# A change to a kernel

A Trainium2 kernel in raw Bass. Each change is traced through the code before it is run; then its result is given, and at the end why.

## The inputs

From the reference program:

~~~python
kernel_name = 'mk_adj_preln_d2_adj_r2_c76716'
_drawn_inputs = setup_inputs
def setup_inputs(seed: int=0):
    np.random.seed(seed)
    _w = jnp.asarray
    def _rec_inputs():
        import jax
        import jax.numpy as jnp
        _gk = jax.random.key(seed)
        x = -0.000929 + 1 * jax.random.normal(jax.random.fold_in(_gk, 1), (4096, 128), jnp.float32)
        _a = jax.random.bernoulli(jax.random.fold_in(_gk, 2), 0.00195312, (4096, 4096))
        _a = jnp.logical_or(_a, jnp.swapaxes(_a, -1, -2))
        _a = jnp.logical_or(_a, jnp.eye(4096, dtype=bool))
        adj = _a.astype(jnp.int32)
        return (x, adj)
    x, adj = _rec_inputs()
    def _L0_gnn_setup():
        import jax, jax.numpy as jnp
        import numpy as np
        from jax import lax
        N = 4096
        D = 128
        CHUNK = 128
        key = jax.random.key(seed)
        k1, k2 = jax.random.split(key)
        x = jax.random.normal(k1, (N, D), dtype=jnp.float32)
        adj = jax.random.randint(k2, (N, N), 0, 2, dtype=jnp.int32)
        return {'x': x, 'adj': adj}
    _L0_gnn_all = _L0_gnn_setup()
    _L0_gnn_in = {k: v for k, v in _L0_gnn_all.items() if k in ()}
    del _L0_gnn_all
    def _L1_gnn_setup():
        import jax, jax.numpy as jnp
        import numpy as np
        N = 4096
        D_IN = 128
        D_OUT = 128
        ALPHA = 0.2
        NEG = -9000000000000000.0
        key = jax.random.key(seed)
        k1, k2, k3, k4 = jax.random.split(key, 4)
        input = jax.random.normal(k1, (N, D_IN), dtype=jnp.float32)
        adj = jax.random.randint(k2, (N, N), 0, 2, dtype=jnp.int32)
        lim_w = 1.414 * np.sqrt(6.0 / (D_IN + D_OUT))
        W = jax.random.uniform(k3, (D_IN, D_OUT), jnp.float32, -lim_w, lim_w)
        lim_a = 1.414 * np.sqrt(6.0 / (2 * D_OUT + 1))
        a = jax.random.uniform(k4, (2 * D_OUT, 1), jnp.float32, -lim_a, lim_a)
        return {'input': input, 'adj': adj, 'W': W, 'a': a}
    _L1_gnn_all = _L1_gnn_setup()
    _L1_gnn_in = {k: v for k, v in _L1_gnn_all.items() if k in ('W', 'a')}
    del _L1_gnn_all
    return {'x': x, 'adj': adj, 'L1_gnn_W': _L1_gnn_in['W'], 'L1_gnn_a': _L1_gnn_in['a']}
def setup_inputs(seed=0):
    import zlib
    import numpy as np
    out = dict(_drawn_inputs(seed))
    spreads = {}
    factors = {}
    for name, (base, spread) in spreads.items():
        noise = np.random.default_rng([zlib.crc32(name.encode()), seed]).standard_normal(out[name].shape)
        drawn = base * np.exp(spread * noise) if base else spread * noise
        out[name] = jnp.asarray(drawn.astype(out[name].dtype))
    for name, factor in factors.items():
        out[name] = (out[name] * factor).astype(out[name].dtype)
    return out
~~~

## The kernel

This version passes the check below. Parts that the changes do not touch are left out, as marked.

~~~python
import math
import concourse.bass as bass
from concourse import mybir
from contextlib import ExitStack
F32, F16, I32, U16 = mybir.dt.float32, mybir.dt.float16, mybir.dt.int32, mybir.dt.uint16
ALU, ACT, AX = mybir.AluOpType, mybir.ActivationFunctionType, mybir.AxisListType
P = 128
N = 4096
D = 128
C = N // P
TI = 512
TILES = N // TI
ROWS = TI // P
PAIR = 2
STEPS = C // PAIR
UNIT = 4
UNITS = STEPS // UNIT
UCOLS = UNIT * PAIR * P
W = PAIR * TI
MARK = 1024.0
HSCALE = 4096.0
QUAD = 4
SUBSETS = 1 << QUAD
GROUPS = C // QUAD
WORDS = GROUPS * P
SLOTS = 8
FETCHES = 6
NG = 4
MID = 64.5
EPS = 1e-5
FAR = 2.0 ** 93
ALPHA = 0.2
TINY = 1e-18
STEEP_LOG = 32.0
STEEP = math.exp(STEEP_LOG)
def gnn_two_layers(nc, x, adj, w, a, out):
    ctx = ExitStack()
    with ctx:
        def sb(name, shape, dt, at=None):
            return (at or ctx).enter_context(nc.sbuf_tensor(name, shape, dt))
# ... lines 41 to 45 left out
        edge_units = nc.dram_tensor("edge_units", (TILES * UNITS * P, UNIT * W), F16).ap()
        subset_max = nc.dram_tensor("subset_max", (SUBSETS * WORDS, D), F32).ap()
        w_in, x1_in = ctx.enter_context(nc.semaphore("w_in")), ctx.enter_context(nc.semaphore("x1_in"))
# ... lines 49 to 51 left out
        with ExitStack() as maxima:
# ... lines 53 to 55 left out
            with ExitStack() as layer0:
# ... lines 57 to 60 left out
                layers(nc, adj, x_rows, w, a, edge_units, subset_max, out_rows, w_sb, a12, w_in, x1, x1_in, h_hi, h_lo, ident_h, ident32, order_w, bit_w, word,
                       best, left, found)
def wait_apart(eng, sem, value, passed):
    eng.wait_ge(sem, value)
    eng.sem_inc(passed, 1)
def layers(nc, adj, x_rows, w, a, edge_units, subset_max, out_rows, w_sb, a12, w_in, hs, x1_in, h_hi, h_lo, ident_h, ident32, order_w, bit_w, word,
           best, left, found):
    ctx = ExitStack()
    with ctx:
        sb = lambda name, shape, dt: ctx.enter_context(nc.sbuf_tensor(name, shape, dt))
        ps = lambda name, shape, dt: ctx.enter_context(nc.psum_tensor(name, shape, dt))
        sem = lambda name: ctx.enter_context(nc.semaphore(name))
        PAIRS = TILES * STEPS
        LAG = 6
        RESTS = 6
        KEEP = 2
        KEPT = 3
        STAGES = 4
        LOADS = PAIRS // KEEP
        AHEAD = 4
        KCOLS = KEEP * PAIR * P
        stage = sb("stage", [P, STAGES, ROWS, KCOLS], I32)
        ones_h = sb("ones_h", [P, P], F16)
        edge_t = sb("edge_t", [P, KEPT * KEEP, W], F16)
        depth = sb("depth", [P, 4, W], F16)
        first = sb("first", [P, 4, W], F16)
        second = sb("second", [P, 4, W], F16)
        rest = sb("rest", [P, RESTS, W], F16)
        acc = sb("acc", [P, 2, W], F32)
        keys = sb("keys", [P, 2, ROWS, WORDS], F32)
        tops = sb("tops", [P, C, SLOTS], I32)
        neg = sb("neg", [P, 1], F32)
        mid = sb("mid", [P, 1], F32)
        ones = sb("ones", [P, P], F32)
        over = sb("over", [P, 2], F32)
        std_eps = sb("std_eps", [P, C + 2], F32)
        curves_sb = sb("curves_sb", [P, 2 * C + 7], F32)
        redo_flag = sb("redo_flag", [1, 1], I32)
        pick_ps = [ps(f"pick_ps{i}", [P, W], F32) for i in range(2)]
        order_ps = ps("order_ps", [P, W], F32)
        late_ps = ps("late_ps", [P, W], F32)
        flip_ps, key_ps = late_ps[:, 0:TI].bitcast(F16), late_ps[:, TI:W]
        HALF = C // 2
        EIGHTH = C // 8
        QUARTER = C // 4
        xs = best.rearrange("p (c d) -> p c d", d=D)
        lent = found.rearrange("p n s d -> p (n s d)")
        word_i = lent[:, 0:WORDS].bitcast(I32).rearrange("p (g w) -> p g w", g=GROUPS)
        diff_i, diff = lent[:, WORDS:WORDS + P].bitcast(I32), lent[:, WORDS + P:WORDS + 2 * P]
        x_stats = lent[:, WORDS + 2 * P:WORDS + 2 * P + 6 * C].rearrange("p (c s) -> p c s", s=6)
        x_mom = lent[:, WORDS + 4 * P:WORDS + 4 * P + 2 * C].rearrange("p (c s) -> p c s", s=2)
        x_std, x_rstd, x_eps = lent[:, WORDS + 5 * P:WORDS + 5 * P + C], lent[:, WORDS + 6 * P:WORDS + 6 * P + C], lent[:, WORDS + 7 * P:WORDS + 7 * P + 1]
        x_in = [sem(f"x_in{i}") for i in range(4)]
        iotas, x_var, x_root, x_step = sem("iotas"), sem("x_var"), sem("x_root"), sem("x_step")
        hs_ready, hi_ready, lo_ready = sem("hs_ready"), sem("hi_ready"), sem("lo_ready")
        lo_first = sem("lo_first")
        landed = [sem(f"landed{i}") for i in range(STAGES)]
        kept = [sem(f"kept{i}") for i in range(KEPT)]
        consts_made = sem("consts_made")
        flipped, edge_ready, ordered = sem("flipped"), sem("edge_ready"), sem("ordered")
        first_ready, depth_ready, second_ready, rest_ready = sem("first_ready"), sem("depth_ready"), sem("second_ready"), sem("rest_ready")
        picked, raised = sem("picked"), sem("raised")
        digested, keyed, folded = sem("digested"), sem("keyed"), sem("folded")
        topped, halved, reduced = sem("topped"), sem("halved"), sem("reduced")
        gathered = [[sem(f"gathered{i}_{k}") for k in range(2)] for i in range(NG)]
        chained, cleared = sem("subset_joined"), sem("subset_cleared")
        saved = [sem(f"saved{i}") for i in range(4)]
        saved_one = sem("saved_one")
        over_ready = sem("over_ready")
        again_go, again_in, again_sel, again_pick, again_max = (sem("again_" + e) for e in ("go", "in", "sel", "pick", "max"))
        apart_pe, apart_dve, apart_sp = (sem("apart_" + e) for e in ("pe", "dve", "sp"))
        anew_x, anew_rows, anew_mom, anew_std, anew_scaled, anew_h, anew_col, anew_moved, anew_step = (
            sem("anew_" + e) for e in ("x", "rows", "mom", "std", "scaled", "h", "col", "moved", "step"))
        CHAINS = ((3, 1, 2), (7, 3, 4), (15, 7, 8), (11, 3, 8), (5, 1, 4), (13, 5, 8), (6, 2, 4), (14, 6, 8), (9, 1, 8), (10, 2, 8), (12, 4, 8))
        SINGLES = {1: 0, 2: 1, 4: 2, 8: 3}
        subset_rows = subset_max.rearrange("(m p g) d -> m p g d", p=P, g=GROUPS)
        one_of = lambda b: hs.rearrange("p (g b) d -> p b g d", b=QUAD)[:, b, :, :]
        spare = lambda i: keys[:, 1, i, :].rearrange("p (g d) -> p g d", d=D)
        slot_of = {m: i % 4 for i, (m, _, _) in enumerate(CHAINS)}
        many_of = lambda m: one_of(SINGLES[m]) if m in SINGLES else spare(slot_of[m])
        GR = C // ROWS
        LAST = GR - 1
        PARTS = ((0, 1), (1, 2), (2, 4), (4, 6), (6, LAST), (LAST, GR))
        TRIO = 3
        ORDER = [(q, c) for lo, hi in ((0, 2),) + PARTS[2:] for q in range(TRIO) for c in range(lo * ROWS, hi * ROWS)]
        ORDER += [(q, c) for q in range(TRIO, TILES) for c in range(C)]
        PLACE = {at: n for n, at in enumerate(ORDER)}
        ENDS = [PLACE[q, C - 1] for q in range(TILES)]
        LOADED = list(dict.fromkeys(q * UNITS + c // (UNIT * PAIR) for q, c in ORDER))
        UNIT_AT = {m: k for k, m in enumerate(LOADED)}
        UNIT_END = [max(n for n, (q, c) in enumerate(ORDER) if q * UNITS + c // (UNIT * PAIR) == m) for m in LOADED]
        HALVED = (PAIRS - 1 - STEPS - 2 - LAG) // QUAD + 1
        EDGES = 4
        WEIGHTS = 6
        ALL = TILES * C
        PER = UNIT * PAIR
# ... lines 157 to 166 left out
        def carve(cols):
            marks[0] += cols
            return room[:, marks[0] - cols:marks[0]]
# ... lines 170 to 178 left out
        APART = TI // 2
        THIRD = 136
# ... lines 181 to 215 left out
        with nc.Block() as block:
            @block.sync
            def _(sp):
                def load(n):
                    q, u = n // (STEPS // KEEP), n % (STEPS // KEEP)
                    sp.dma_start(stage[:, n % STAGES, :, :],
                                 adj[q * TI:(q + 1) * TI, u * KCOLS:(u + 1) * KCOLS].rearrange("(r p) j -> p r j", p=P)).then_inc(landed[n % STAGES], 16)
                def keep(n):
                    at, m = n % KEPT * KEEP, n * KEEP // UNIT
                    to = n * KEEP % UNIT * W
                    sp.wait_ge(edge_ready, (n + 1) * KEEP)
                    sp.dma_start(edge_units[m * P:(m + 1) * P, to:to + KEEP * W],
                                 edge_t[:, at:at + KEEP, :].rearrange("p s n -> p (s n)")).then_inc(kept[n % KEPT], 16)
# ... lines 229 to 246 left out
                for m in range(EDGES):
                    sp.wait_ge(flipped, (LOADS - STAGES + m + 1) * KEEP)
                    at = LOADED[m]
                    sp.dma_start(units[:, m, :], edge_units[at * P:(at + 1) * P, :]).then_inc(edge_in[m], 16)
# ... lines 251 to 262 left out
                with sp.If(redo > 0):
                    sp.dma_start(hs[:, :, :], x_rows).then_inc(anew_x, 16)
                    with sp.Fori(0, TILES) as q:
                        with sp.Fori(0, UNITS) as u:
                            with sp.Fori(0, UNIT * PAIR) as k:
                                wait_apart(sp, again_go, (q * UNITS + u) * (UNIT * PAIR) + k + 1, apart_sp)
                                sp.dma_start(edge_t[:, 0, 0:TI], edge_units[bass.ds((q * UNITS + u) * P, P), bass.ds(k * TI, TI)]).then_inc(again_in, 16)
                    with sp.Fori(0, C) as r:
                        wait_apart(sp, redo_go, r + 1, passed_sp)
# ... lines 272 to 277 left out
            def _(pool):
                pool.iota(diff_i, pattern=[[1, P]], base=0, channel_multiplier=-1).then_inc(iotas, 1)
                pool.iota(word_i, pattern=[[1, GROUPS], [GROUPS, P]], base=0, channel_multiplier=0).then_inc(iotas, 1)
                pool.wait_ge(hs_ready, 4)
                for i in range(2, 8):
                    pool.wait_ge(hi_ready, i // 2 + 1)
                    part = slice(i * EIGHTH, (i + 1) * EIGHTH)
                    nc.gpsimd.tensor_tensor(h_lo[:, part, :], hs[:, part, :], h_hi[:, part, :], ALU.subtract).then_inc(lo_ready, 1)
                pool.wait_ge(hs_ready, 4)
                for m, b in SINGLES.items():
                    nc.gpsimd.dma_start(subset_rows[m], one_of(b)).then_inc(saved_one, 16)
                for i, (m, part, bit) in enumerate(CHAINS):
                    pool.wait_ge(chained, i + 1)
                    nc.gpsimd.dma_start(subset_rows[m], spare(i % 4)).then_inc(saved[i % 4], 16)
                pool.wait_ge(saved[3], 32)
                nc.gpsimd.memset(spare(3), 0.0).then_inc(cleared, 1)
                pool.wait_ge(cleared, 1)
                nc.gpsimd.dma_start(subset_rows[0], spare(3)).then_inc(saved[3], 16)
                pool.wait_ge(saved_one, 64)
                for i in range(4):
                    pool.wait_ge(saved[i], 48)
                for n in range(C):
                    if n == LAST * ROWS - 2:
                        pool.wait_ge(folded, LAST)
                        pool.wait_ge(w_in, 48)
                        nc.gpsimd.tensor_scalar(a_wide[:, D:2 * D], ones[:, :], a12[:, 0:1], None, ALU.mult).then_inc(wide_made, 1)
                        nc.gpsimd.tensor_scalar(a_wide[:, 0:D], ones[:, :], a12[:, 1:2], None, ALU.mult).then_inc(wide_made, 1)
                    pool.wait_ge(topped, n + 1)
                    if n >= NG:
                        pool.wait_ge(reduced, n - NG + 1)
                    for s in range(FETCHES):
                        if n < LAST * ROWS - 1:
                            pool.wait_ge(raised, 2 * (STEPS + 2 + QUAD * n) + 4 + s)
                        else:
                            b, t = (n, s - 2) if s >= 2 else (n - 1, FETCHES + s - 2)
                            pool.wait_ge(gathered[b % NG][t % 2], 16 * (FETCHES // 2 * (b // NG) + t // 2 + 1))
                        nc.gpsimd.indirect_dma_start(found[:, n % NG, s, :], None, subset_max,
                                                     bass.IndirectOffsetOnAxis(tops[:, n, s:s + 1], 0)).then_inc(gathered[n % NG][s % 2], 16)
                def cut(q):
                    if q >= 2:
                        pool.wait_ge(stored[q % 2], 16 * (q // 2))
                    pool.wait_ge(normed, (q + 1) * ROWS)
                    al, ll = att[:, q % 2, :, :], low[:, q % 2, :, :]
                    nc.gpsimd.tensor_scalar(ll, al, 0.0, None, ALU.min).then_inc(low_made, 1)
                    nc.gpsimd.tensor_scalar(al, al, 0.0, -1.0, ALU.max, ALU.add).then_inc(kept_made, 1)
                    pool.wait_ge(kept_made, q + 1)
                    nc.gpsimd.tensor_tensor(al, al, x1[:, q * ROWS:(q + 1) * ROWS, :], ALU.add).then_inc(summed_up, 1)
                    pool.wait_ge(summed_up, q + 1)
                    pool.wait_ge(low_exp, q + 1)
                    nc.gpsimd.tensor_tensor(ll, ll, al, ALU.add).then_inc(finished, 1)
                    pool.wait_ge(finished, q + 1)
                    nc.gpsimd.dma_start(out_rows[:, q * ROWS:(q + 1) * ROWS, :], ll).then_inc(stored[q % 2], 16)
                for q in range(TILES - 1):
                    cut(q)
            @block.scalar
            def _(act):
                def edges(g):
                    act.wait_ge(flipped, g + 1)
                    n = g // KEEP
                    if g % KEEP == 0 and n >= KEPT:
                        act.wait_ge(kept[n % KEPT], 16 * (n // KEPT))
                    nc.scalar.activation(edge_t[:, g % (KEPT * KEEP), :], flip_ps[:, :].bitcast(U16), ACT.Sign).then_inc(edge_ready, 1)
                def select(g):
                    act.wait_ge(ordered, g + 1)
                    if g >= 4:
                        act.wait_ge(picked, 2 * g - 7)
                        act.wait_ge(second_ready, g // 2 - 1)
                        act.wait_ge(rest_ready, g // 2 - 1)
                    nc.scalar.activation(first[:, g % 4, :], order_ps[:, :], ACT.Relu, scale=-1.0, bias=neg[:, :]).then_inc(first_ready, 1)
                    nc.scalar.activation(depth[:, g % 4, :], order_ps[:, :], ACT.Abs, bias=mid[:, :]).then_inc(depth_ready, 1)
                def key(n):
                    q, g = n // GROUPS, n % GROUPS
                    if n == GROUPS:
                        for i in range(4):
                            act.wait_ge(saved[i], 48)
                    if g == 0 and q >= 2:
                        act.wait_ge(topped, ROWS * (q - 1))
                    act.wait_ge(digested, 2 * n + 2)
                    nc.scalar.activation(keys[:, q % 2, :, g * P:(g + 1) * P], key_ps[:, :].rearrange("p (r w) -> p r w", w=P), ACT.Copy).then_inc(keyed, 1)
                def spread(i):
                    half = slice(i * HALF, (i + 1) * HALF)
                    act.wait_ge(x_var, i + 1)
                    nc.scalar.activation(x_std[:, half], x_mom[:, half, 1], ACT.Sqrt, bias=x_eps).then_inc(x_root, 1)
                def high(i):
                    part = slice(i * QUARTER, (i + 1) * QUARTER)
                    act.wait_ge(hs_ready, i + 1)
                    nc.scalar.activation(h_hi[:, part, :], hs[:, part, :], ACT.Copy).then_inc(hi_ready, 1)
                def move(g):
                    act.wait_ge(col_put, g + 1)
                    nc.scalar.activation(group(h_t, g), col_ps(g)[:, :], ACT.Copy).then_inc(col_took, 1)
                def root(i):
                    lo, hi = PARTS[i]
                    act.wait_ge(mom_made, i + 1)
                    nc.scalar.activation(std[:, lo * ROWS:hi * ROWS], mom[:, lo * ROWS:hi * ROWS, 1], ACT.Sqrt, bias=eps[:, :]).then_inc(std_made, 1)
                def normalise(i):
                    lo, hi = PARTS[i]
                    act.wait_ge(scaled, i + 1)
                    for g in range(lo, hi):
                        for c in range(g * ROWS, (g + 1) * ROWS):
                            nc.scalar.activation(h[:, c, :], x1[:, c, :], ACT.Relu, scale=rstd[:, c:c + 1], bias=shift[:, c:c + 1]).then_inc(h_made, 1)
                        if g > lo:
                            move(g - 1)
# ... lines 380 to 385 left out
                select(0)
                high(1)
                edges(2)
                select(1)
                edges(3)
                select(2)
                high(2)
                high(3)
                for g in range(PAIRS):
                    if g % 2 == 0 and g >= 4:
                        key(g // 2 - 2)
                    if g + 3 < PAIRS:
                        select(g + 3)
                    if g + AHEAD < PAIRS:
                        edges(g + AHEAD)
                    if g == PAIRS - 4:
                        act.wait_ge(small_put, 1)
                        nc.scalar.activation(w_t[:, :], wt_ps, ACT.Copy).then_inc(small_took, 1)
                    if g == PAIRS - 3:
                        act.wait_ge(small_put, 2)
                        nc.scalar.activation(w_sb[:, D:D + 1], wa_ps[:, 0:1], ACT.Copy).then_inc(small_took, 1)
                        nc.scalar.activation(wa[:, :], wa_ps, ACT.Copy).then_inc(small_took, 1)
                    if g == PAIRS - 2:
                        root(0)
# ... lines 410 to 414 left out
                def curve(g):
                    act.wait_ge(wh_put, g + 1)
                    nc.scalar.activation(slope[:, g * ROWS:(g + 1) * ROWS], t_of(g), ACT.Exp, scale=1.0 - ALPHA, bias=shifts[:, 0:1])
                    nc.scalar.activation(gain[:, g * ROWS:(g + 1) * ROWS], t_of(g), ACT.Exp, scale=ALPHA, bias=shifts[:, 1:2]).then_inc(curves, 1)
                    nc.scalar.activation(wh[:, g * ROWS:(g + 1) * ROWS, D], t_of(g), ACT.Exp, scale=ALPHA, bias=shifts[:, 1:2]).then_inc(wh_last, 1)
                def bound(q):
                    if q >= 4:
                        act.wait_ge(made, ENDS[q - 4] + 1)
                    act.wait_ge(source_put, q + 1)
                    nc.scalar.activation(limit[:, q % 4, :], source_ps(q)[:, :], ACT.Exp, scale=ALPHA - 1.0, bias=shifts[:, 0:1]).then_inc(limited, 1)
                def gather_wh(g):
                    act.wait_ge(curves, g + 1)
                    for c in range(g * ROWS, (g + 1) * ROWS):
                        nc.scalar.activation(wh[:, c, 0:D], wh_of(g, c % ROWS), ACT.Copy, scale=gain[:, c:c + 1]).then_inc(wh_made, 1)
                def norm(q):
                    act.wait_ge(rden_made, q + 1)
                    if q >= 2:
                        act.wait_ge(finished, q - 1)
                    for b in range(ROWS):
                        r = q * ROWS + b
                        nc.scalar.activation(att[:, q % 2, b, :], out_ps(q, b)[:, 0:D], ACT.Copy, scale=rden[:, r:r + 1]).then_inc(normed, 1)
                    if q == TILES - 1:
                        act.wait_ge(last_low, 1)
                    else:
                        act.wait_ge(low_made, q + 1)
                    nc.scalar.activation(low[:, q % 2, :, :], low[:, q % 2, :, :], ACT.Exp).then_inc(low_exp, 1)
# ... lines 441 to 469 left out
                with act.If(redo > 0):
                    act.wait_ge(anew_mom, 1)
                    nc.scalar.activation(std, mom[:, :, 1], ACT.Sqrt, bias=eps[:, :]).then_inc(anew_std, 1)
                    act.wait_ge(anew_scaled, 1)
                    for c in range(C):
                        nc.scalar.activation(h[:, c, :], x1[:, c, :], ACT.Relu, scale=rstd[:, c:c + 1], bias=shift[:, c:c + 1]).then_inc(anew_h, 1)
                    for g in range(GR):
                        act.wait_ge(anew_col, g + 1)
                        nc.scalar.activation(group(h_t, g), banks[g][:, :], ACT.Copy).then_inc(anew_moved, 1)
                    for g in range(GR):
                        act.wait_ge(redo_put, 10 + g)
                        nc.scalar.activation(wh[:, g * ROWS:(g + 1) * ROWS, 0:D], banks[g][:, :].rearrange("p (c d) -> p c d", d=D), ACT.Copy).then_inc(redo_wh, 1)
                    with act.Fori(0, C) as r:
                        wait_apart(act, redo_shift, r + 1, passed_act)
                        nc.scalar.activation(score, score, ACT.Exp, bias=top[:, 1:2]).then_inc(redo_exp, 1)
                        wait_apart(act, redo_low, r + 1, passed_act)
                        nc.scalar.activation(low[:, 0, 0, :], low[:, 0, 0, :], ACT.Exp).then_inc(redo_lexp, 1)
                act.end_ifs()
            @block.tensor
            def _(pe):
                def flip(g):
# ... lines 491 to 495 left out
                    if g >= 1:
                        pe.wait_ge(edge_ready, g)
                    for c in range(PAIR):
                        for r in range(ROWS):
# ... lines 500 to 503 left out
                def rank(g):
                    pe.wait_ge(edge_ready, g + 1)
                    if g >= 1:
                        pe.wait_ge(depth_ready, g)
                    for c in range(PAIR):
                        last = nc.tensor.matmul(order_ps[:, c * TI:(c + 1) * TI], order_w[:, :], edge_t[:, g % (KEPT * KEEP), c * TI:(c + 1) * TI],
                                                start=True, stop=True)
                    last.then_inc(ordered, 1)
                def pick(g, k):
                    p = g % STEPS
                    if k == 0:
                        pe.wait_ge(first_ready, g + 1)
                        if g < STEPS // 4:
                            pe.wait_ge(lo_first, 1)
                        elif g < STEPS:
                            pe.wait_ge(lo_ready, g * PAIR // EIGHTH - 1)
                    else:
                        pe.wait_ge(second_ready, g // 2 + 1)
                    if g >= 1:
                        pe.wait_ge(raised, 2 * (g - 1) + k + 1)
                    s = first[:, g % 4, :] if k == 0 else second[:, g % 4, :]
                    for c in range(PAIR):
                        for part, half_h in enumerate((h_hi, h_lo)):
                            last = nc.tensor.matmul(pick_ps[k][:, c * TI:(c + 1) * TI], half_h[:, p * PAIR + c, :],
                                                    s[:, c * TI:(c + 1) * TI], start=part == 0, stop=part == 1)
                    last.then_inc(picked, 1)
                def digest(n, half):
                    if half == 0:
                        pe.wait_ge(rest_ready, n + 1)
                        if n >= 1:
                            pe.wait_ge(keyed, n)
                        nc.tensor.matmul(key_ps[:, :], ones_h[0:1, :], word[0:1, n % GROUPS:n % GROUPS + 1, :].broadcast_to((1, ROWS, P)), start=True, stop=False)
                    for r in range(half * ROWS // 2, (half + 1) * ROWS // 2):
                        for b in range(QUAD):
                            g, c = 2 * n + b // PAIR, b % PAIR
                            last = nc.tensor.matmul(key_ps[:, r * P:(r + 1) * P], rest[:, g % RESTS, c * TI + r * P:c * TI + (r + 1) * P],
                                                    bit_w[:, b, :], start=False, stop=r == ROWS - 1 and b == QUAD - 1)
                    last.then_inc(digested, 1)
                def rows(g):
                    if g == 0:
                        pe.wait_ge(depth_ready, PAIRS)
                        pe.wait_ge(folded, 2)
                    elif g == 2:
                        pe.wait_ge(folded, 4)
                        pe.wait_ge(raised, 2 * PAIRS - 1)
                    elif g == 4:
                        pe.wait_ge(col_took, 4)
                    elif g == 5:
                        pe.wait_ge(limited, 3)
                    elif g == 6:
                        pe.wait_ge(col_took, 5)
                    elif g == LAST:
                        pe.wait_ge(folded, TILES)
                        pe.wait_ge(joined, LAST)
                    for c in range(ROWS):
# ... lines 559 to 568 left out
                        pe.wait_ge(joined, 6)
                    else:
                        pe.wait_ge(col_took, g)
                    pe.wait_ge(h_made, (g + 1) * ROWS)
                    for c in range(ROWS):
                        last = nc.tensor.transpose(col_ps(g)[:, c * P:(c + 1) * P], h[:, g * ROWS + c, :], ident32[:, :])
                    last.then_inc(col_put, 1)
                def sources(q):
                    if q == 0:
                        pe.wait_ge(raised, 2 * PAIRS)
                    elif q == 1:
                        pe.wait_ge(limited, 1)
                    elif q == 3:
                        pe.wait_ge(col_took, GR)
                    elif q == 4:
                        pe.wait_ge(joined, GR)
                    elif q > 4:
                        pe.wait_ge(limited, q - 1)
                    if q < TRIO:
                        pe.wait_ge(col_took, q + 1)
                    nc.tensor.matmul(source_ps(q)[:, :], wa[:, D:2 * D], group(h_t, q), start=True, stop=True).then_inc(source_put, 1)
                def project(g):
# ... lines 591 to 594 left out
                    elif g == 1:
                        pe.wait_ge(keyed, PAIRS // 2)
                    else:
                        pe.wait_ge(wh_made, g * ROWS)
# ... lines 599 to 630 left out
                for g in range(PAIRS):
# ... lines 632 to 636 left out
                    if g == PAIRS - 4:
                        pe.wait_ge(edge_ready, PAIRS)
                        pe.wait_ge(w_in, 48)
                        nc.tensor.transpose(wt_ps, w_sb[:, 0:D], ident32[:, :]).then_inc(small_put, 1)
# ... lines 641 to 688 left out
                with pe.If(redo > 0):
# ... lines 690 to 709 left out
                    for g in range(8):
                        nc.tensor.matmul(banks[g][:, :], wa[:, 0:D], h_t[:, g * TI:(g + 1) * TI], start=True, stop=True).then_inc(redo_put, 1)
                    pe.wait_ge(redo_took, 1)
                    for c in range(C):
# ... lines 714 to 735 left out
            def _(dve):
                V = nc.vector
                def chain(i):
                    m, part, bit = CHAINS[i]
                    if i >= 4:
                        dve.wait_ge(saved[i % 4], 16 * (i // 4))
                    if i:
                        dve.wait_ge(chained, i)
                    V.tensor_tensor(spare(i % 4), many_of(part), one_of(SINGLES[bit]), ALU.max).then_inc(chained, 1)
                def seconds(m):
                    at = 2 * m % 4
                    dve.wait_ge(depth_ready, 2 * m + 2)
                    if m >= 2:
                        dve.wait_ge(picked, 4 * (m - 1))
                    V.tensor_scalar(second[:, at:at + 2, :], depth[:, at:at + 2, :], MID - 1, None, ALU.is_equal).then_inc(second_ready, 1)
                def rests(m):
                    at, to = 2 * m % 4, 2 * m % RESTS
                    if 2 * m >= RESTS:
                        dve.wait_ge(digested, 2 * (m - RESTS // 2 + 1))
                    V.tensor_scalar(rest[:, to:to + 2, :], depth[:, at:at + 2, :], MID - 1.5, None, ALU.is_lt).then_inc(rest_ready, 1)
                def take(g, k):
                    q, p = g // STEPS, g % STEPS
                    dve.wait_ge(picked, 2 * g + k + 1)
                    if p == 0 and k == 0:
                        if q >= 2:
                            dve.wait_ge(folded, q - 1)
                        V.tensor_scalar(acc[:, q % 2, :], pick_ps[k][:, :], 0.0, None, ALU.max).then_inc(raised, 1)
                    else:
                        dve.wait_ge(raised, 2 * g + k)
                        V.tensor_tensor(acc[:, q % 2, :], pick_ps[k][:, :], acc[:, q % 2, :], ALU.max).then_inc(raised, 1)
                def fold(q):
                    dve.wait_ge(raised, 2 * (q + 1) * STEPS)
                    V.tensor_tensor(best[:, q * TI:(q + 1) * TI], acc[:, q % 2, 0:TI], acc[:, q % 2, TI:W], ALU.max).then_inc(folded, 1)
                def search(n):
                    dve.wait_ge(keyed, (n // ROWS + 1) * GROUPS)
                    V.max(tops[:, n, :], keys[:, n // ROWS % 2, n % ROWS, :]).then_inc(topped, 1)
                def halve(n, i):
                    low, high = ((0, 3), (3, 6)) if i == 0 else ((0, 1), (1, 2)) if i == 1 else ((0, 1), (2, 3))
                    if i == 0:
                        for k in range(2):
                            dve.wait_ge(gathered[n % NG][k], 16 * FETCHES // 2 * (n // NG + 1))
                    else:
                        dve.wait_ge(halved, 2 * n + i)
                    low, high = found[:, n % NG, low[0]:low[1], :], found[:, n % NG, high[0]:high[1], :]
                    if i < 2:
                        V.tensor_tensor(low, low, high, ALU.max).then_inc(halved, 1)
                    else:
                        V.tensor_tensor(left[:, n:n + 1, :], low, high, ALU.max).then_inc(reduced, 1)
                steps = [0]
                def follow(ins):
                    steps[0] += 1
                    ins.then_inc(x_step, 1)
                    dve.wait_ge(x_step, steps[0])
                def x_stat(i):
                    for k in range(2 * i, 2 * i + 2):
                        dve.wait_ge(x_in[k], 16)
                        for c in range(k * QUARTER, (k + 1) * QUARTER):
                            last = V.bn_stats(x_stats[:, c, :], xs[:, c, :])
                    follow(last)
                def x_moments(i):
                    for c in range(i * HALF, (i + 1) * HALF):
                        last = V.bn_aggr(x_mom[:, c, :], x_stats[:, c, :])
                    last.then_inc(x_var, 1)
# ... lines 799 to 807 left out
                    for k in range(2 * i, 2 * i + 2):
                        if k == 3:
                            dve.wait_ge(hi_ready, 1)
                            V.tensor_tensor(h_lo[:, 0:QUARTER, :], hs[:, 0:QUARTER, :], h_hi[:, 0:QUARTER, :], ALU.subtract).then_inc(lo_first, 1)
                        for c in range(k * QUARTER, (k + 1) * QUARTER):
                            last = V.tensor_scalar(hs[:, c, :], xs[:, c, :], x_mom[:, c, 0:1], x_rstd[:, c:c + 1], ALU.subtract, ALU.mult)
                        last.then_inc(hs_ready, 1)
                V.memset(x_eps, EPS)
                V.memset(eps[:, :], EPS)
                V.memset(neg[:, :], 1.0 - MARK)
                V.memset(mid[:, :], MARK - MID)
                V.memset(ones[:, :], 1.0)
                V.memset(ones_h[:, :], 1.0)
                dve.wait_ge(iotas, 1)
                follow(V.tensor_copy(diff, diff_i))
                V.tensor_scalar(ident_h[:, :], diff, 0.0, None, ALU.is_equal)
                follow(V.tensor_scalar(ident32[:, :], diff, 0.0, -MARK, ALU.is_equal, ALU.mult))
                follow(V.scalar_tensor_tensor(out=order_w[:, :], in0=diff, scalar=0.0, in1=ident32[:, :], op0=ALU.is_gt, op1=ALU.add))
                V.tensor_scalar(ident32[:, :], diff, 0.0, None, ALU.is_equal)
                for b in range(QUAD):
# ... lines 828 to 838 left out
                def link(ins):
                    count[0] += 1
                    ins.then_inc(step, 1)
                    dve.wait_ge(step, count[0])
                def merge(g):
                    dve.wait_ge(rows_put, g + 1)
                    dve.wait_ge(reduced, (g + 1) * ROWS)
                    lg = left[:, g * ROWS:(g + 1) * ROWS, :].rearrange("p c d -> p (c d)")
                    V.tensor_tensor(lg, row_ps(g)[:, :], lg, ALU.max).then_inc(joined, 1)
                def add(g):
                    dve.wait_ge(joined, g + 1)
                    xg = x1[:, g * ROWS:(g + 1) * ROWS, :].rearrange("p c d -> p (c d)")
                    lg = left[:, g * ROWS:(g + 1) * ROWS, :].rearrange("p c d -> p (c d)")
                    V.scalar_tensor_tensor(out=xg, in0=lg, scalar=1.0 / HSCALE, in1=xg, op0=ALU.mult, op1=ALU.add).then_inc(x1_made, 1)
                def stat(g):
                    dve.wait_ge(x1_made, g + 1)
                    for c in range(g * ROWS, (g + 1) * ROWS):
                        last = V.bn_stats(stats[:, c, :], x1[:, c, :])
                    link(last)
                def moments(i):
                    lo, hi = PARTS[i]
                    for c in range(lo * ROWS, hi * ROWS):
                        last = V.bn_aggr(mom[:, c, :], stats[:, c, :])
                    link(last)
                    V.sem_inc(mom_made, 1)
                def scales(i):
                    lo, hi = PARTS[i]
                    cut = lambda t: t[:, lo * ROWS:hi * ROWS]
                    mean, spread = mom[:, lo * ROWS:hi * ROWS, 0], mom[:, lo * ROWS:hi * ROWS, 1]
                    V.tensor_scalar(cut(var), spread, EPS, None, ALU.add)
                    dve.wait_ge(std_made, i + 1)
                    link(V.reciprocal(cut(rstd), cut(std)))
                    link(V.tensor_tensor(cut(square), cut(rstd), cut(rstd), ALU.mult))
                    link(V.tensor_tensor(cut(square), cut(square), cut(var), ALU.mult))
                    link(V.tensor_scalar(cut(square), cut(square), -0.5, 1.5, ALU.mult, ALU.add))
                    link(V.tensor_tensor(cut(rstd), cut(rstd), cut(square), ALU.mult))
                    V.scalar_tensor_tensor(out=cut(shift), in0=mean, scalar=-1.0, in1=cut(rstd), op0=ALU.mult, op1=ALU.mult).then_inc(scaled, 1)
                seconds(0)
                for g in range(PAIRS):
                    q, p = g // STEPS, g % STEPS
                    take(g, 0)
                    if g % 2 == 0:
                        rests(g // 2)
                    elif g + 1 < PAIRS:
                        seconds(g // 2 + 1)
                    if g == PAIRS - 2:
                        scales(0)
                    if g == PAIRS - 1:
                        stat(1)
                        moments(1)
# ... lines 889 to 909 left out
                def cap(q):
                    dve.wait_ge(limited, q + 1)
                    V.tensor_scalar(limit[:, q % 4, :], limit[:, q % 4, :], STEEP, None, ALU.min).then_inc(capped, 1)
                    dve.wait_ge(capped, q + 1)
                def weigh(n):
                    q, c = ORDER[n]
                    m, k = UNIT_AT[q * UNITS + c // PER], c % PER
                    if k == 0:
                        dve.wait_ge(edge_in[m % EDGES], 16 * (m // EDGES + 1))
                    if n >= WEIGHTS:
                        dve.wait_ge(mixed, n - WEIGHTS + 1)
                    V.scalar_tensor_tensor(out=weight[:, n % WEIGHTS, :], in0=limit[:, q % 4, :], scalar=slope[:, c:c + 1],
                                           in1=units[:, m % EDGES, k * TI:(k + 1) * TI], op0=ALU.max, op1=ALU.mult).then_inc(made, 1)
                def sums(q):
                    dve.wait_ge(mixed, ENDS[max(q, TRIO - 1)] + 1)
                    for b in range(ROWS):
                        r = q * ROWS + b
                        V.tensor_copy(den[:, r:r + 1], out_ps(q, b)[:, D:D + 1]).then_inc(den_made, 1)
                def invert(q):
                    dve.wait_ge(den_made, (q + 1) * ROWS)
                    V.reciprocal(rden[:, q * ROWS:(q + 1) * ROWS], den[:, q * ROWS:(q + 1) * ROWS]).then_inc(rden_made, 1)
                dve.wait_ge(wh_put, 1)
                V.tensor_reduce(peaks[:, 0:1], t_of(0), AX.X, ALU.max).then_inc(t_top, 1)
                merge(2)
                dve.wait_ge(t_turned, 1)
                V.tensor_reduce(peaks[0:1, 1:2], turn_ps, AX.X, ALU.max).then_inc(t_all, 1)
                merge(3)
                dve.wait_ge(t_spread, 1)
                V.tensor_scalar(shifts[:, 1:2], spread_ps, -ALPHA, None, ALU.mult).then_inc(shifted, 1)
                V.tensor_scalar(shifts[:, 0:1], spread_ps, ALPHA - 1.0, None, ALU.mult).then_inc(shifted, 1)
                search(C - 4)
                def join(n):
                    for i in range(3):
                        halve(n, i)
# ... lines 944 to 1044 left out
                with dve.If(redo > 0):
# ... lines 1046 to 1096 left out
                    STEPS_R = 8
# ... lines 1098 to 1126 left out
def kernel(x, adj, L1_gnn_W, L1_gnn_a):
# ... lines 1128 to 1132 left out
    for name, arr in (("x", x), ("adj", adj), ("w", L1_gnn_W), ("a", L1_gnn_a)):
        arr = np.ascontiguousarray(arr)
        arrays[name] = arr
        args.append(nc.dram_tensor(name, arr.shape, mybir.dt.from_np(arr.dtype), kind="ExternalInput").ap())
    out = nc.dram_tensor("out", (N, D), F32, kind="ExternalOutput").ap()
# ... lines 1138 to 1141 left out
~~~

## The check

Each version is built for the chip and then run in the instruction-level simulator with its race detector on. The run must end, and the outputs must be finite and agree with the reference within bounds. A version can fail by a data race, a semaphore race, a deadlock, NaN or inf, wrong values, a read of memory that it has not written, or a refusal by the build. The simulator fills memory that was never written with NaN and refuses most reads of bytes that still belong to an earlier tile.

## Change 1, to the kernel above

~~~diff
--- before.py
+++ after.py
@@ -2,7 +2,7 @@
 import concourse.bass as bass
 from concourse import mybir
 from contextlib import ExitStack
-F32, F16, I32, U16 = mybir.dt.float32, mybir.dt.float16, mybir.dt.int32, mybir.dt.uint16
+F32, F16, I32 = mybir.dt.float32, mybir.dt.float16, mybir.dt.int32
 ALU, ACT, AX = mybir.AluOpType, mybir.ActivationFunctionType, mybir.AxisListType
 P = 128
 N = 4096
@@ -19,6 +19,7 @@
 W = PAIR * TI
 MARK = 1024.0
 HSCALE = 4096.0
+ONE_BITS = 15360.0
 QUAD = 4
 SUBSETS = 1 << QUAD
 GROUPS = C // QUAD
@@ -89,8 +90,6 @@
         acc = sb("acc", [P, 2, W], F32)
         keys = sb("keys", [P, 2, ROWS, WORDS], F32)
         tops = sb("tops", [P, C, SLOTS], I32)
-        neg = sb("neg", [P, 1], F32)
-        mid = sb("mid", [P, 1], F32)
         ones = sb("ones", [P, P], F32)
         over = sb("over", [P, 2], F32)
         std_eps = sb("std_eps", [P, C + 2], F32)
@@ -99,7 +98,7 @@
         pick_ps = [ps(f"pick_ps{i}", [P, W], F32) for i in range(2)]
         order_ps = ps("order_ps", [P, W], F32)
         late_ps = ps("late_ps", [P, W], F32)
-        flip_ps, key_ps = late_ps[:, 0:TI].bitcast(F16), late_ps[:, TI:W]
+        flip_ps, flip_i, key_ps = late_ps[:, 0:TI].bitcast(F16), late_ps[:, 0:TI].bitcast(I32), late_ps[:, TI:W]
         HALF = C // 2
         EIGHTH = C // 8
         QUARTER = C // 4
@@ -119,7 +118,7 @@
         consts_made = sem("consts_made")
         flipped, edge_ready, ordered = sem("flipped"), sem("edge_ready"), sem("ordered")
         first_ready, depth_ready, second_ready, rest_ready = sem("first_ready"), sem("depth_ready"), sem("second_ready"), sem("rest_ready")
-        picked, raised = sem("picked"), sem("raised")
+        picked, begun, raised = sem("picked"), sem("begun"), sem("raised")
         digested, keyed, folded = sem("digested"), sem("keyed"), sem("folded")
         topped, halved, reduced = sem("topped"), sem("halved"), sem("reduced")
         gathered = [[sem(f"gathered{i}_{k}") for k in range(2)] for i in range(NG)]
@@ -131,6 +130,11 @@
         apart_pe, apart_dve, apart_sp = (sem("apart_" + e) for e in ("pe", "dve", "sp"))
         anew_x, anew_rows, anew_mom, anew_std, anew_scaled, anew_h, anew_col, anew_moved, anew_step = (
             sem("anew_" + e) for e in ("x", "rows", "mom", "std", "scaled", "h", "col", "moved", "step"))
+        def took(eng, g, k):
+            if g % STEPS == 0 and k == 0:
+                eng.wait_ge(begun, g // STEPS + 1)
+            else:
+                eng.wait_ge(raised, 2 * g + k - g // STEPS)
         CHAINS = ((3, 1, 2), (7, 3, 4), (15, 7, 8), (11, 3, 8), (5, 1, 4), (13, 5, 8), (6, 2, 4), (14, 6, 8), (9, 1, 8), (10, 2, 8), (12, 4, 8))
         SINGLES = {1: 0, 2: 1, 4: 2, 8: 3}
         subset_rows = subset_max.rearrange("(m p g) d -> m p g d", p=P, g=GROUPS)
@@ -307,7 +311,7 @@
                         pool.wait_ge(reduced, n - NG + 1)
                     for s in range(FETCHES):
                         if n < LAST * ROWS - 1:
-                            pool.wait_ge(raised, 2 * (STEPS + 2 + QUAD * n) + 4 + s)
+                            took(pool, STEPS + 2 + QUAD * n + (3 + s) // 2, (3 + s) % 2)
                         else:
                             b, t = (n, s - 2) if s >= 2 else (n - 1, FETCHES + s - 2)
                             pool.wait_ge(gathered[b % NG][t % 2], 16 * (FETCHES // 2 * (b // NG) + t // 2 + 1))
@@ -336,15 +340,20 @@
                     n = g // KEEP
                     if g % KEEP == 0 and n >= KEPT:
                         act.wait_ge(kept[n % KEPT], 16 * (n // KEPT))
-                    nc.scalar.activation(edge_t[:, g % (KEPT * KEEP), :], flip_ps[:, :].bitcast(U16), ACT.Sign).then_inc(edge_ready, 1)
+                    nc.scalar.activation(edge_t[:, g % (KEPT * KEEP), :].bitcast(I32), flip_i[:, :], ACT.Copy, scale=ONE_BITS).then_inc(edge_ready, 1)
                 def select(g):
                     act.wait_ge(ordered, g + 1)
                     if g >= 4:
                         act.wait_ge(picked, 2 * g - 7)
                         act.wait_ge(second_ready, g // 2 - 1)
                         act.wait_ge(rest_ready, g // 2 - 1)
-                    nc.scalar.activation(first[:, g % 4, :], order_ps[:, :], ACT.Relu, scale=-1.0, bias=neg[:, :]).then_inc(first_ready, 1)
-                    nc.scalar.activation(depth[:, g % 4, :], order_ps[:, :], ACT.Abs, bias=mid[:, :]).then_inc(depth_ready, 1)
+                    nc.scalar.activation(first[:, g % 4, :], order_ps[:, :], ACT.Relu, scale=-1.0, bias=1.0 - MARK).then_inc(first_ready, 1)
+                    nc.scalar.activation(depth[:, g % 4, :], order_ps[:, :], ACT.Abs, bias=MARK - MID).then_inc(depth_ready, 1)
+                def begin(q):
+                    act.wait_ge(picked, 2 * q * STEPS + 1)
+                    if q >= 2:
+                        act.wait_ge(folded, q - 1)
+                    nc.scalar.activation(acc[:, q % 2, :], pick_ps[0][:, :], ACT.Relu).then_inc(begun, 1)
                 def key(n):
                     q, g = n // GROUPS, n % GROUPS
                     if n == GROUPS:
@@ -392,6 +401,8 @@
                 high(2)
                 high(3)
                 for g in range(PAIRS):
+                    if g % STEPS == 0:
+                        begin(g // STEPS)
                     if g % 2 == 0 and g >= 4:
                         key(g // 2 - 2)
                     if g + 3 < PAIRS:
@@ -520,7 +531,7 @@
                     else:
                         pe.wait_ge(second_ready, g // 2 + 1)
                     if g >= 1:
-                        pe.wait_ge(raised, 2 * (g - 1) + k + 1)
+                        took(pe, g - 1, k)
                     s = first[:, g % 4, :] if k == 0 else second[:, g % 4, :]
                     for c in range(PAIR):
                         for part, half_h in enumerate((h_hi, h_lo)):
@@ -545,7 +556,7 @@
                         pe.wait_ge(folded, 2)
                     elif g == 2:
                         pe.wait_ge(folded, 4)
-                        pe.wait_ge(raised, 2 * PAIRS - 1)
+                        took(pe, PAIRS - 1, 0)
                     elif g == 4:
                         pe.wait_ge(col_took, 4)
                     elif g == 5:
@@ -575,7 +586,7 @@
                     last.then_inc(col_put, 1)
                 def sources(q):
                     if q == 0:
-                        pe.wait_ge(raised, 2 * PAIRS)
+                        took(pe, PAIRS - 1, 1)
                     elif q == 1:
                         pe.wait_ge(limited, 1)
                     elif q == 3:
@@ -754,17 +765,12 @@
                         dve.wait_ge(digested, 2 * (m - RESTS // 2 + 1))
                     V.tensor_scalar(rest[:, to:to + 2, :], depth[:, at:at + 2, :], MID - 1.5, None, ALU.is_lt).then_inc(rest_ready, 1)
                 def take(g, k):
-                    q, p = g // STEPS, g % STEPS
+                    q = g // STEPS
                     dve.wait_ge(picked, 2 * g + k + 1)
-                    if p == 0 and k == 0:
-                        if q >= 2:
-                            dve.wait_ge(folded, q - 1)
-                        V.tensor_scalar(acc[:, q % 2, :], pick_ps[k][:, :], 0.0, None, ALU.max).then_inc(raised, 1)
-                    else:
-                        dve.wait_ge(raised, 2 * g + k)
-                        V.tensor_tensor(acc[:, q % 2, :], pick_ps[k][:, :], acc[:, q % 2, :], ALU.max).then_inc(raised, 1)
+                    took(dve, g + (k - 1), 1 - k)
+                    V.tensor_tensor(acc[:, q % 2, :], pick_ps[k][:, :], acc[:, q % 2, :], ALU.max).then_inc(raised, 1)
                 def fold(q):
-                    dve.wait_ge(raised, 2 * (q + 1) * STEPS)
+                    took(dve, (q + 1) * STEPS - 1, 1)
                     V.tensor_tensor(best[:, q * TI:(q + 1) * TI], acc[:, q % 2, 0:TI], acc[:, q % 2, TI:W], ALU.max).then_inc(folded, 1)
                 def search(n):
                     dve.wait_ge(keyed, (n // ROWS + 1) * GROUPS)
@@ -814,8 +820,6 @@
                         last.then_inc(hs_ready, 1)
                 V.memset(x_eps, EPS)
                 V.memset(eps[:, :], EPS)
-                V.memset(neg[:, :], 1.0 - MARK)
-                V.memset(mid[:, :], MARK - MID)
                 V.memset(ones[:, :], 1.0)
                 V.memset(ones_h[:, :], 1.0)
                 dve.wait_ge(iotas, 1)
@@ -876,7 +880,8 @@
                 seconds(0)
                 for g in range(PAIRS):
                     q, p = g // STEPS, g % STEPS
-                    take(g, 0)
+                    if p > 0:
+                        take(g, 0)
                     if g % 2 == 0:
                         rests(g // 2)
                     elif g + 1 < PAIRS:
~~~

### Trace

1. The hunks, in order.
   - `U16` goes; `ONE_BITS = 15360.0` and `flip_i`, an I32 view of `late_ps[:, 0:TI]`, come; the tiles `neg` and `mid` go with their memsets.
   - Semaphore `begun` and helper `took` come. Pool fetch pacing, `pick`, `rows(2)`, `sources(0)`, `take` and `fold` wait through `took`.
   - `edges` writes `edge_t` as I32 by a scaled Copy. `select` has float biases.
   - `begin(q)` on ScalarE writes `acc[:, q % 2, :]` from `pick_ps[0]`. It is called at the top of each ACT iteration with `g % STEPS == 0`.
   - `take` loses its first-of-tile branch, and the DVE loop skips `take(g, 0)` at p = 0.

2. Shapes in `edges`. `late_ps[:, 0:TI]` is 512 fp32 columns, one 2 KiB bank. Its F16 view has 1024 elements and `flip_i` has 512 words. `edge_t[:, g % 6, :]` has 1024 F16, so 512 words as I32, and each slot starts at a multiple of 2048 bytes. Both sides are [128, 512] and word aligned. ScalarE may read any dtype in PSUM, and the output is in SBUF. The shapes are legal.

3. Are the values right? The old code took the sign of each u16, and `adj` is bool cast to int32, so each half-word should be 0 or 1. The lines that fill it in `flip` are left out. A word is lo + 65536·hi: 0, 1, 65536 or 65537. Times 15360 gives 0, 15360, 1006632960 and 1006648320. The Trainium skill's ScalarE page says compute is fp32 inside. 65537 needs 17 bits, and 15·65537 = 983055 needs 20, so every product is exact. All are below 2^31. The bits are 0x3C00 in either half, which is fp16 1.0, and the half order is kept. The result equals Sign exactly.

4. Float biases. `1.0 - MARK` = -1023.0 and `MARK - MID` = 959.5 are the values the two tiles held, both exact in fp32. The skill page on ScalarE says ACTIVATE takes scale and bias as immediates or as [128,1] pointers, so the operand form is legal for the hardware. No printed line still reads `neg` or `mid`, and the memsets removed carried no increment of their own.

5. The arithmetic of `took`. In tile q the takes up to (g, k) number 2g+k+1, and q+1 of them are now `begin`. So `raised` after (g, k) is 2g+k-q, the value waited for. Check: (0,1) gives 1; (15,1) gives 31; (16,1) in tile 1 gives 32, the next increment; (127,1) gives 254+1-7 = 248, and 256-8 = 248 increments exist. `rows(2)` waits for 247, `sources(0)` for 248. The counts hold, and all `raised` increments are on DVE, all `begun` on ScalarE.

6. Is `acc` ordered across engines? At g = 16, `take(16, 1)` calls `took(dve, 16, 0)`, that is `begun >= 2`, before reading `acc[:, 1, :]`. `take(17, 0)` calls `took(dve, 16, 1)`, `raised >= 32`. For g = 0, `take(0, 1)` waits for `begun >= 1`. The reverse way, `begin(2)` rewrites slot 0 after `act.wait_ge(folded, 1)`, which is `fold(0)`, itself behind `raised >= 31`. `begin(7)` waits for `folded >= 6`, so `fold(5)`, the last reader of slot 1, is done. Closed in both directions.

7. Can PE overwrite `pick_ps[0]`, or meet ScalarE in its banks? `begin(q)` waits for `picked >= 32q + 1`, the completion of pick(16q, 0). The next writer, pick(16q+1, 0), calls `took(pe, 16q, 0)`, `begun >= q + 1`. pick(16q, 0) itself waits for take(16q-1, 0). Meanwhile DVE reads only `pick_ps[1]`, which is other banks: the four PSUM tensors shown are 4 KiB each. At the end, `raised >= 247` lies behind `begun >= 8` through take(112, 1). No collision.

8. Does skipping `take(g, 0)` remove a wait that `rests` leaned on? `rests(g // 2)` reads `depth`, whose readiness was waited for by `seconds(m)`: `depth_ready, 2 * m + 2`, earlier on DVE. Its ring wait is `digested`. `select` refuses to rewrite `depth` until `second_ready` and `rest_ready` reach g//2-1. Nothing here used the dropped `picked` wait.

9. Pool pacing. Old value 2(18+4n)+4+s; new pair g' = 18+4n+(3+s)//2, k = (3+s)%2, so 2g'+k+1 is the same point. At n = 0, s = 0: (19, 1). At n = 3, s = 1: (32, 0), which becomes `begun >= 3`. At n = 26, s = 5: (126, 0), `raised >= 245`, below 248. Every one is reachable.

10. Does `begin` block ScalarE in a cycle? At g = 0 it waits for pick(0, 0), which needs `first_ready >= 1` from `select(0)` in the prologue and `lo_first` from DVE, which needs `hi_ready >= 1`. `hi_ready` is the first increment of `high`, and the lines before `select(0)` are left out. At g = 16, pick(16, 0) needs `select(16)`, issued at ACT iteration 13, and take(15, 0). `folded >= q - 1` was formerly waited for on DVE itself at this point, so `fold(q-2)` precedes it in DVE order.

11. What may PE ask for before pick(16, 0)? A flip of 20 needs `edge_ready >= 20`, given at ACT iteration 15; a rank of 19 needs `edge_ready >= 20` and `depth_ready >= 19`, also given by iteration 15. A digest of 7 placed ahead of pick(16, 0) would need `keyed >= 7`, that is `key(6)`, which ScalarE issues at iteration 16 after `begin(1)`; that order would hang. The PE lines which fix the place of `digest` are left out, so this stays unsettled and no cycle is shown. Digest of 6 needs only `key(5)`, from iteration 14.

12. `begin` uses Relu of `pick_ps[0]`, the same as max with 0. Its neighbours on ScalarE, `key` and `select`, touch `late_ps`, `order_ps`, `keys`, `first` and `depth`, none of which it shares.

13. Weighing. The riskiest new access is ScalarE's write of `acc` in front of DVE's take(g, 1); `eng.wait_ge(begun, g // STEPS + 1)` closes it, and `act.wait_ge(folded, q - 1)` closes the reuse. The integer trick is exact. The remaining doubt is the unseen PE order of step 11, a possible hang; after it comes an unseen use of a removed name. The forecast is a pass.

Verdict before the run: it passes the check (chance of passing: 84 in 100).

### Result

The version passed the check. It also gave the right result on a Trainium2 chip.

## Why change 1 passed

A near version failed with a semaphore race:

~~~text
SemaphoreRace: PE (I-3630) waits for semaphore $130 raised >= 32, which can be met by DVE (I-9621) (incremented it to 32) and also by Activation (I-1610) (incremented it to 33): on hardware the wait may pass after either.
~~~

From that version to this one (the hunks that bear on the fault; 4 others are left out):

~~~diff
--- before.py
+++ after.py
@@ -119,5 +119,5 @@
         flipped, edge_ready, ordered = sem("flipped"), sem("edge_ready"), sem("ordered")
         first_ready, depth_ready, second_ready, rest_ready = sem("first_ready"), sem("depth_ready"), sem("second_ready"), sem("rest_ready")
-        picked, raised = sem("picked"), sem("raised")
+        picked, begun, raised = sem("picked"), sem("begun"), sem("raised")
         digested, keyed, folded = sem("digested"), sem("keyed"), sem("folded")
         topped, halved, reduced = sem("topped"), sem("halved"), sem("reduced")
@@ -131,4 +131,9 @@
         anew_x, anew_rows, anew_mom, anew_std, anew_scaled, anew_h, anew_col, anew_moved, anew_step = (
             sem("anew_" + e) for e in ("x", "rows", "mom", "std", "scaled", "h", "col", "moved", "step"))
+        def took(eng, g, k):
+            if g % STEPS == 0 and k == 0:
+                eng.wait_ge(begun, g // STEPS + 1)
+            else:
+                eng.wait_ge(raised, 2 * g + k - g // STEPS)
         CHAINS = ((3, 1, 2), (7, 3, 4), (15, 7, 8), (11, 3, 8), (5, 1, 4), (13, 5, 8), (6, 2, 4), (14, 6, 8), (9, 1, 8), (10, 2, 8), (12, 4, 8))
         SINGLES = {1: 0, 2: 1, 4: 2, 8: 3}
@@ -349,5 +354,5 @@
                     if q >= 2:
                         act.wait_ge(folded, q - 1)
-                    nc.scalar.activation(acc[:, q % 2, :], pick_ps[0][:, :], ACT.Relu).then_inc(raised, 1)
+                    nc.scalar.activation(acc[:, q % 2, :], pick_ps[0][:, :], ACT.Relu).then_inc(begun, 1)
                 def key(n):
                     q, g = n // GROUPS, n % GROUPS
@@ -527,5 +532,5 @@
                         pe.wait_ge(second_ready, g // 2 + 1)
                     if g >= 1:
-                        pe.wait_ge(raised, 2 * (g - 1) + k + 1)
+                        took(pe, g - 1, k)
                     s = first[:, g % 4, :] if k == 0 else second[:, g % 4, :]
                     for c in range(PAIR):
~~~

The change easily breaks where `begin` moves the first raise of each tile to ScalarE while the other raises stay on DVE. The rule comes from the message: a wait must not be reachable through an increment that it did not count and that is ordered neither after the wait nor after the increments it counted.

In the near version `begin` ended in `.then_inc(raised, 1)`, and `pick` waited for `2 * (g - 1) + k + 1`. For pick(16, 1) that is 32, meant for take(15, 1) on DVE. But `begin(1)` waits only for `picked >= 33`, given by pick(16, 0), which itself needs just take(15, 0). So `begin(1)` and take(15, 1) are unordered, and either can bring `raised` to 32. That is likely the pair in the message: DVE at 32, Activation at 33. On hardware pick(16, 1) could then overwrite `pick_ps[1]` while take(15, 1) reads it (not run).

Here `begin` increments `begun`, and `took` waits for `raised, 2 * g + k - g // STEPS`. For (15, 1) that is 31, which only DVE can supply, in its chain of takes. A tile's first raise is awaited by `begun, g // STEPS + 1`, which only ScalarE increments.

The trace in hindsight. The forecast was right. Step 5 decides it: it recounts the waits (31 after take(15, 1), 248 at the end) and notes that "all `raised` increments are on DVE, all `begun` on ScalarE", exactly what the near version lacked. It does not spell out which two increments would otherwise compete. Steps 6 and 7 close the reuse of `acc` and `pick_ps[0]`.



Steps 3, 10 and 11 leaned on left-out lines: `flip`, the start of the ScalarE block and the PE order. The result settles the doubts: the values are right, no removed name is still needed, and PE does not place the digest of 7 ahead of pick(16, 0), since with `key(6)` behind `begin(1)` that would hang.

To carry over. When one step of a counted chain moves to another engine, check for every wait on the semaphore whether each increment it does not count is ordered after the wait or after the increments it counts; if not, give the moved increment its own semaphore and recount every wait on the old one, as `took` does.
